# A change to a kernel

A Trainium2 kernel in raw Bass. Each change is traced through the code before it is run; then its result is given, and at the end why.

## The inputs

From the reference program:

~~~python
kernel_name = 'mk_hybrid_d1_jaxref_r4_4eb8dd'
~~~

The reference program's inputs, by name, type and shape:

~~~text
L0_attn_a_x: float32 [4, 1024, 256]
L0_attn_a_Wq: float32 [256, 256]
L0_attn_a_Wk: float32 [256, 256]
L0_attn_a_Wv: float32 [256, 256]
L0_attn_a_Wo: float32 [256, 256]
L0_attn_b_w_qkv: float32 [768, 256]
L0_attn_b_w_fc: float32 [256, 256]
L0_attn_b_b_fc: float32 [256]
L0_attn_b_gamma: float32 [256]
L0_attn_b_beta: float32 [256]
L0_ffn_norm_scale: float32 [256]
L0_ffn_gate_w: float32 [256, 8]
L0_ffn_gate_b: float32 [8]
L0_ffn_mlp1_w: float32 [8, 256, 1024]
L0_ffn_mlp1_b: float32 [8, 1024]
L0_ffn_mlp2_w: float32 [8, 512, 256]
L0_ffn_mlp2_b: float32 [8, 256]
~~~

## The kernel

This version passes the check below. Parts that the changes do not touch are left out, as marked.

~~~python
from contextlib import ExitStack
import concourse.bass as bass
from concourse import mybir
F32 = mybir.dt.float32
BF16 = mybir.dt.bfloat16
I32 = mybir.dt.int32
I16 = mybir.dt.int16
ALU = mybir.AluOpType
ACT = mybir.ActivationFunctionType
AX = mybir.AxisListType
P = 128
B, S, D = 4, 1024, 256
T = B * S
NT = T // P
KD = D // P
# ... lines 16 to 19 left out
QB = S // P
# ... lines 21 to 79 left out
def project_qkv(nc, mem, g, x_dram, qk_dram):
    CH = T // 512
    n = mem.sb("n", [P, 2, 4, D])
    nT = mem.sb("nT", [P, 2, KD, 512])
# ... lines 84 to 90 left out
    p_t = mem.ps("p_t", [P, KD, 512])
# ... lines 92 to 118 left out
    with nc.Block(no_gpsimd_drain=True) as block:
# ... lines 120 to 167 left out
        def _(act):
            def root(c, s):
                act.wait_ge(mv_done, c + 1)
                act.activation(std[:, s, :], mv[:, s, :, 1], ACT.Sqrt, bias=g["eps"][:, :]).then_inc(std_done, 1)
# ... lines 172 to 180 left out
            def turned(c, s):
                act.wait_ge(t_done, c + 1)
                act.copy(nT[:, s, 1, :], p_t[:, 1, :]).then_inc(nT1_done, 1)
# ... lines 184 to 187 left out
            act.activation(std[:, 0, 0:2], mv[:, 0, 0:2, 1], ACT.Sqrt, bias=g["eps"][:, :]).then_inc(std_front, 1)
            act.wait_ge(mv_done, 1)
            act.activation(std[:, 0, 2:4], mv[:, 0, 2:4, 1], ACT.Sqrt, bias=g["eps"][:, :]).then_inc(std_done, 1)
# ... lines 191 to 211 left out
        def _(dve):
# ... lines 213 to 256 left out
            def turned(c, s):
                dve.wait_ge(t_done, c + 1)
                dve.tensor_copy(nT[:, s, 0, :], p_t[:, 0, :]).then_inc(nT0_done, 1)
# ... lines 260 to 292 left out
        def _(pe):
            def turn(c, s):
                pe.wait_ge(n_done, c + 1)
                for k in range(KD):
                    for t in range(4):
                        mm = pe.transpose(p_t[:, k, t * P:(t + 1) * P], n[:, s, t, k * P:(k + 1) * P], g["ident"][:, :])
# ... lines 299 to 303 left out
            for half, ready in enumerate((n_front, n_done)):
                pe.wait_ge(ready, 1)
                for k in range(KD):
                    for t in (2 * half, 2 * half + 1):
                        mm = pe.transpose(p_t[:, k, t * P:(t + 1) * P], n[:, 0, t, k * P:(k + 1) * P], g["ident"][:, :])
# ... lines 309 to 324 left out
            def step(c, s, first, last):
                pe.wait_ge(nT0_done, c + 1)
                pe.wait_ge(nT1_done, c + 1)
                for m in range(4):
                    if not (first and s == 0 and m < 2):
                        pe.wait_ge(rest_done, 4 * c + m - 1)
                    for k in range(KD):
                        mm = pe.matmul(p_qk[:, m % 2, :], w3[:, m // 2, k, (m % 2) * P:(m % 2 + 1) * P],
                                       nT[:, s, k, :], start=(k == 0), stop=(k == KD - 1))
                    mm.then_inc(qk_done, 1)
                    first_scores(c, m)
                for half, (copied, done) in enumerate(((v0_copied, v0_done), (v1_copied, v1_done))):
# ... lines 337 to 340 left out
                    for t in range(2):
                        for k in range(KD):
                            mm = pe.matmul(p_v[:, half, t, :], nT[:, s, k, (2 * half + t) * P:(2 * half + t + 1) * P],
# ... lines 344 to 383 left out
def attend_a(nc, mem, g, qk_dram, o_dram):
# ... lines 385 to 395 left out
    OT = [mem.sb("OT", [P, 512])[:, :], g["xs"][:, :, :].rearrange("p s d -> p (s d)")]
# ... lines 397 to 424 left out
    with nc.Block(no_gpsimd_drain=True) as block:
# ... lines 426 to 479 left out
        def _(act):
# ... lines 481 to 489 left out
            def step(u, s):
                first = is_first(u)
                for i, (kb, h, n, a, b) in enumerate(steps):
# ... lines 493 to 495 left out
                    act.activation(weights(kb, slice(h, h + n), a, b),
                                   key_scores(u, i)[:, 0:n * (b - a)].rearrange("p (n w) -> p n w", n=n),
                                   ACT.Exp, scale=DK ** -0.5).then_inc(exp_done, 1)
# ... lines 499 to 538 left out
        def _(pe):
# ... lines 540 to 562 left out
            def scores_by_key(u, s, i):
# ... lines 564 to 566 left out
                elif i < RING and not is_first(u) or u < U - 1 and i >= RING:
# ... lines 568 to 595 left out
            def step(u, s):
# ... lines 597 to 600 left out
                for what in UNIT_ORDER if u < U - 1 else LAST_ORDER:
# ... lines 602 to 606 left out
                    elif what == "q":
# ... lines 608 to 610 left out
                        elif done < count:
                            scores_by_query(u + 2, (s + 2) % 3, k - NI)
                        done = min(done + 1, count)
                    elif int(what) < QB - 2:
                        values_of_pair(u, s, int(what))
                    elif not is_first(u):
# ... lines 617 to 623 left out
def out_rows(nc, mem, g, o_dram, t_dram, acc):
# ... lines 625 to 634 left out
    shift = mem.sb("shift", [P, NT])
# ... lines 636 to 640 left out
    p_t = mem.ps("p_t", [P, 2, 512])
# ... lines 642 to 648 left out
    n_done, t_done, added, tp_done, tT_done, l_done = (
# ... lines 650 to 661 left out
    def x_of(j):
        return g["X"][:, j, :]
# ... lines 664 to 671 left out
    with nc.Block(no_gpsimd_drain=True) as block:
        @block.sync
        def _(sp):
# ... lines 675 to 699 left out
            sp.dma_start(srep[:, :], g["scale"].partition_broadcast(P)).then_inc(c_in, 16)
# ... lines 701 to 712 left out
        def _(pe):
# ... lines 714 to 738 left out
            def turn(j):
                pe.wait_ge(t_done, j + 1)
                if j >= 2:
                    pe.wait_ge(tT_done, j - 1)
                for k in range(KD):
                    mm = pe.transpose(p_t[:, j % 2, k * P:(k + 1) * P], t_of(j)[:, k * P:(k + 1) * P], g["ident"][:, :])
                mm.then_inc(tp_done, 1)
            def logits(j):
                if j < NT - 2:
                    pe.wait_ge(tT_done, j + 1)
                else:
                    pe.wait_ge(tT_last, j - (NT - 2) + 1)
                if j == 0:
                    pe.wait_ge(c_in, 48)
                for k in range(KD):
                    mm = pe.matmul(p_l[:, E * j:E * (j + 1)], tT[:, j % 2, k * P:(k + 1) * P], gw[:, k, :],
                                   start=(k == 0), stop=(k == KD - 1), skip_group_check=True)
                mm.then_inc(l_done, 1)
            for j in range(STEPS):
# ... lines 758 to 765 left out
                if 0 <= j - 9 < NT:
                    logits(j - 9)
        @block.scalar
        def _(act):
# ... lines 770 to 774 left out
            def deviations(c):
                at = slice(GROUP * c, GROUP * (c + 1))
                act.wait_ge(mv_done, c + 1)
                act.activation(root[:, 0, at], g["mv"][:, at, 1], ACT.Sqrt, bias=g["eps"][:, :]).then_inc(root_done, 1)
                act.activation(root[:, 1, at], g["mv"][:, at, 1], ACT.Sqrt, bias=g["eps2"][:, :], scale=1.0 + EPS
                               ).then_inc(root_done, 1)
            def normal(j):
# ... lines 782 to 785 left out
                act.activation(n_of(j), x_of(j), ACT.Identity, scale=inv[:, 0, j:j + 1], bias=shift[:, j:j + 1]
                               ).then_inc(n_done, 1)
            def turned(j):
# ... lines 789 to 791 left out
                act.copy(tT[:, j % 2, :], p_t[:, j % 2, 0:D]).then_inc(tT_done, 1)
# ... lines 793 to 804 left out
        def _(dve):
# ... lines 806 to 819 left out
            def add(j):
                dve.wait_ge(px_done, j + 1)
                dve.tensor_tensor(x_of(j), p_x[:, j % 2, 0:D], x_of(j), ALU.add).then_inc(x_done, 1)
            def statistics(j):
                dve.wait_ge(x_done, j + 1)
                ins = dve.bn_stats(g["st6"][:, j, :], x_of(j))
# ... lines 826 to 832 left out
            def coefficients(c):
# ... lines 834 to 837 left out
                dve.scalar_tensor_tensor(out=shift[:, at], in0=g["mv"][:, at, 0], scalar=-1.0, in1=inv[:, 0, at],
                                         op0=ALU.mult, op1=ALU.mult).then_inc(coef_done, 1)
                dve.tensor_tensor(inv[:, 1, at], inv[:, 1, at], root[:, 0, at], ALU.mult).then_inc(coef_done, 1)
            def scaled(j):
                dve.wait_ge(n_done, j + 1)
                if j == 0:
                    dve.wait_ge(c_in, 48)
                if j >= T_GROUPS * GROUP:
                    dve.wait_ge(tp_done, j - T_GROUPS * GROUP + 1)
                    dve.wait_ge(t_out[j // GROUP % T_GROUPS], 16)
                dve.scalar_tensor_tensor(out=t_of(j), in0=n_of(j), scalar=inv[:, 1, j:j + 1],
                                         in1=srep[:, :], op0=ALU.mult, op1=ALU.mult).then_inc(t_done, 1)
            def add_normal(j):
                dve.tensor_tensor(x_of(j), x_of(j), n_of(j), ALU.add).then_inc(added_last, 1)
            for j in range(STEPS):
                if j < NT:
                    inverse_sums(j)
                if 0 <= j - 8 < NT:
                    scaled(j - 8)
# ... lines 857 to 867 left out
            for j in (NT - 2, NT - 1):
                dve.wait_ge(tp_done, j + 1)
                dve.wait_ge(l_done, j - 1)
                dve.tensor_copy(tT[:, j % 2, :], p_t[:, j % 2, 0:D]).then_inc(tT_last, 1)
        @block.gpsimd
        def _(pool):
            for j in range(HELD):
                pool.wait_ge(n_done, j + 1)
                pool.tensor_tensor(x_of(j), x_of(j), n_of(j), ALU.add).then_inc(added, 1)
def rank(nc, mem, g, t_dram, w_dram):
# ... lines 878 to 906 left out
    p_w = mem.ps("p_w", [P, 512])
# ... lines 908 to 917 left out
    with nc.Block(no_gpsimd_drain=True) as block:
# ... lines 919 to 931 left out
        def _(act):
# ... lines 933 to 935 left out
            act.copy(wT[:, :], p_w[0:Q, 0:P]).then_inc(wT_done, 1)
# ... lines 937 to 1045 left out
        def _(pe):
# ... lines 1047 to 1057 left out
            pe.transpose(p_w[0:Q, 0:P], w[:, :, :].rearrange("p r i -> p (r i)"), g["ident"][:, :]
# ... lines 1059 to 1088 left out
def gather_rows(pool, g, t_dram, j):
    pool.indirect_dma_start(out=g["xs"][:, j % 2, :], out_offset=None, in_=t_dram,
# ... lines 1091 to 1098 left out
def experts(nc, mem, g, t_dram, w_dram, acc, spent, ahead):
    ended = list(spent)
    del spent[:]
    xs, xs_in = g["xs"], g["xs_in"]
# ... lines 1103 to 1116 left out
    p_t = mem.ps("p_t", [P, 512])
    p_y = mem.ps("p_y", [P, 2, 512])
    y_out = mem.pool_dma_sem("y_out")
    tp_done, tT_done, g_done, l_done, glu_done, sig_done, lin_done, prod_done, hid_done, py_done, yb_done, y_done = (
        mem.sem(s) for s in ("tp_d", "tT_d", "g_d", "l_d", "glu_d", "sig_d", "lin_d", "prod_d", "hid_d", "py_d", "yb_d", "y_d"))
    copied_g, copied_l = (mem.sem(s) for s in ("copied_g", "copied_l"))
    with nc.Block(no_gpsimd_drain=True) as block:
# ... lines 1124 to 1154 left out
        def _(pe):
            pe.wait_ge(g["w_in"], 16 * (U + NT // 2))
            def rows(j, s, first):
                pe.wait_ge(xs_in[s], 8 * (j - s) + 16)
                if not first:
                    pe.wait_ge(tT_done, j)
                for k in range(KD):
                    mm = pe.transpose(p_t[:, k * P:(k + 1) * P], xs[:, s, k * P:(k + 1) * P], g["ident"][:, :])
# ... lines 1163 to 1186 left out
            def step(j, s, first, last):
# ... lines 1188 to 1190 left out
                pe.wait_ge(tT_done, j + 1)
# ... lines 1192 to 1204 left out
        def _(act):
            def rows(j, s, first):
# ... lines 1207 to 1209 left out
                act.copy(tT[:, s, :], p_t[:, 0:D]).then_inc(tT_done, 1)
# ... lines 1211 to 1218 left out
            def result(j, s, first):
# ... lines 1220 to 1223 left out
                act.activation(y[:, s, :], yb[:, s, :], ACT.Copy, scale=wt[:, bass.ds(j, 1)]).then_inc(y_done, 1)
            rows(0, 0, True)
            def step(j, s, first, last):
# ... lines 1227 to 1234 left out
                act.activation(sig[:, s, :], glu[:, s, :], ACT.Sigmoid, scale=ALPHA).then_inc(sig_done, 1)
# ... lines 1236 to 1239 left out
        def _(dve):
# ... lines 1241 to 1251 left out
            def step(j, s, first, last):
# ... lines 1253 to 1255 left out
                def bias(half):
# ... lines 1257 to 1259 left out
                dve.tensor_tensor(columns(glu), columns(p_g), bias(0), ALU.add).then_inc(g_read, 1)
# ... lines 1261 to 1265 left out
                dve.tensor_tensor(columns(lin), columns(p_l), bias(1), ALU.add).then_inc(l_read, 1)
# ... lines 1267 to 1272 left out
                dve.wait_ge(sig_done, j + 1)
                if not first:
                    dve.wait_ge(py_done, j - 1)
                dve.tensor_tensor(hid[:, s, :], lin[:, s, :], sig[:, s, :], ALU.mult).then_inc(hid_done, 1)
                if not (first and s == 0) and not last:
                    result(j - 1, 1 - s, even[0] if s == 1 else expert_of(j - 1), isinstance(j, int) and j < 3)
                even[0] = e
            in_turn(dve, step, 2)
            result(MT - 1, 0, even[0], False)
def layer_b(nc, mem, g, acc_in, t_dram, acc):
    SCALE = D ** -0.5
    Mw = mem.sb("Mw", [P, KD, D])
    Nw = mem.sb("Nw", [P, KD, D])
    bias = mem.sb("bias", [P, D])
    gam = mem.sb("gam", [P, D])
    bet = mem.sb("bet", [P, D])
    srep = mem.sb("srep", [P, D])
    gw = mem.sb("gw", [P, KD, E])
    nT = mem.sb("nT", [P, 2, KD, S])
    gT = mem.sb("gT", [P, KD, S])
    vsum = mem.sb("vsum", [P, 2, D])
    nsum = mem.sb("nsum", [P, 2, KD, 2])
    nsum_rep = mem.sb("nsum_rep", [P, KD, P])
    root = mem.sb("root", [P, 4, NT])
    inv = mem.sb("inv", [P, 4, NT])
    shift = mem.sb("shift", [P, 3, NT])
    small = mem.sb("small", [P, 2, 5])
    table = mem.sb("table", [P, 1])
    lift = mem.sb("lift", [P, QB // 2])
    lift_done, x_lifted, x_last = (mem.sem(s) for s in ("lift_d", "x_lifted", "x_last"))
    wn, wfT = square_weights(g)
    p_s = mem.ps("p_s", [P, 2, 2, 512])
    p_w = mem.ps("p_w", [P, 2, 512])
    p_t = mem.ps("p_t", [P, 2 * D])
    p_l, p_v = g["p_l"], p_t[:, 0:D]
    IT = 8
    HIDDEN = ({1: (0, 1), 2: (2, 3, 4), 3: (5, 6, 7)}, {1: (0, 1, 2, 3), 2: (4, 5, 6, 7)})
    RESIDUAL = ({2: (0, 1), 3: (2, 3, 4), 4: (5, 6, 7)}, {2: (0, 1, 2), 3: (3, 4, 5), 4: (6, 7)})
    SCALED = ({6: (0, 1), 7: (2, 3)}, {6: (0, 1)})
    c_in, = (mem.sem(s) for s in ("c_in",))
    x_in = [mem.sem(f"x_in{c}") for c in range(NT // 4)]
    ww_done, ww_read, w_done, wa_read, wd_read = (mem.sem(s) for s in ("ww_d", "ww_r", "w_d", "wa_r", "wd_r"))
    st_done, mv_done, root_done, inv_done, coef_done = (
        [mem.sem(f"{s}{i}") for i in range(3)] for s in ("st_d", "mv_d", "root_d", "inv_d", "coef_d"))
    n_done, nb_done, xb_done, hn_done, hg_done, x2_done, n2_done, xn_done, t_done = (
        mem.sem(s) for s in ("n_d", "nb_d", "xb_d", "hn_d", "hg_d", "x2_d", "n2_d", "xn_d", "t_d"))
    ns_done, pv_done, vs_done = (mem.sem(s) for s in ("ns_d", "pv_d", "vs_d"))
    s_done, m_done, e_done, rec_done, mul_done, h_done = (
        mem.sem(s) for s in ("s_d", "m_d", "e_d", "rec_d", "mul_d", "h_d"))
    tp_done, tT_done, l_done = (mem.sem(s) for s in ("tp_d", "tT_d", "l_d"))
    t_out = [mem.pool_dma_sem(f"t_out{s}") for s in range(2)]
    x_out = mem.pool_dma_sem("x_out")
    g["rows_out"] = [(t_out[s], 16 * (NT // 8)) for s in range(2)]
    g["sums_out"] = x_out, 16 * (NT // 4 + 1)
    def n_of(j):
        return g["R"][:, j % 16, :]
    def h_of(j):
        return g["R"][:, 16 + j % 16, :]
    def x_of(j):
# ... lines 1332 to 1341 stand in the diff
        if b < B - 1:
            return slice(QB * b, QB * (b + 1))
        at = QB * (B - 1) + QB // 2 * (b - B + 1)
        return slice(at, at + QB // 2)
    def unit_of(j):
        return j // QB if j < NT - QB // 2 else B
    def first_unit_of(j):
        return j // 4 if j < QB else j // QB + 1
    def t_of(j):
        return h_of(j) if j < NT // 2 else n_of(j)
    def t_at(c):
        return 16 + 4 * c if 4 * c < NT // 2 else 4 * c % 16
    with nc.Block(no_gpsimd_drain=True) as block:
        @block.sync
        def _(sp):
            def load(c):
                sp.dma_start(g["X"][:, 4 * c:4 * c + 4, :],
                             acc_in[4 * c * P:4 * (c + 1) * P, :].rearrange("(t p) d -> p t d", p=P)
                             ).then_inc(x_in[c], 16)
            load(0)
            load(1)
            for c in range(2, 4):
                load(c)
            sp.dma_start(bias[:, :], g["b_fc"].partition_broadcast(P)).then_inc(c_in, 16)
            sp.dma_start(bet[:, :], g["beta"].partition_broadcast(P)).then_inc(c_in, 16)
            sp.dma_start(gam[:, :], g["gamma"].partition_broadcast(P)).then_inc(c_in, 16)
            sp.dma_start(srep[:, :], g["scale"].partition_broadcast(P)).then_inc(c_in, 16)
            sp.dma_start(gw[:, :, :], g["gate_w"].rearrange("(k p) e -> p k e", p=P)).then_inc(c_in, 16)
            for c in range(4, NT // 4):
                if c == NT // 4 - 2:
                    sp.wait_ge(ww_done, 2 * KD)
                load(c)
            for c in range(NT // 4):
                rows = slice(4 * c * P, 4 * (c + 1) * P)
                sp.wait_ge(t_done, 4 * c + 4)
                sp.dma_start(t_dram[rows, :].rearrange("(t p) d -> p t d", p=P),
                             g["R"][:, t_at(c):t_at(c) + 4, :]).then_inc(t_out[c % 2], 16)
                if 4 * c < NT - QB:
                    sp.wait_ge(xn_done, 4 * c + 4)
                elif c == NT // 4 - 2:
                    sp.wait_ge(x_lifted, 4)
                else:
                    sp.wait_ge(x_last, 1)
                sp.dma_start(acc[rows, :].rearrange("(t p) d -> p t d", p=P),
                             g["X"][:, 4 * c:4 * c + 4, :]).then_inc(x_out, 16)
                if c == 1:
                    sp.dma_start(acc[T:T + P, :], g["X"][:, 0, :]).then_inc(x_out, 16)
        @block.gpsimd
        def _(pool):
            def add_bias(j):
                pool.wait_ge(w_done, IT * (j // QB) + 4)
                pool.tensor_tensor(n_of(j), n_of(j), bias[:, :], ALU.add).then_inc(nb_done, 1)
            def add_beta(j):
                pool.wait_ge(n_done, j + 1)
                pool.tensor_tensor(x_of(j), x_of(j), bet[:, :], ALU.add).then_inc(xb_done, 1)
            def times_gamma(j):
                pool.wait_ge(hn_done, j + 1)
                pool.tensor_tensor(h_of(j), h_of(j), gam[:, :], ALU.mult).then_inc(hg_done, 1)
            def add_normal(j):
                pool.wait_ge(n2_done, j + 1)
                pool.tensor_tensor(x_of(j), x_of(j), h_of(j), ALU.add).then_inc(xn_done, 1)
# ... lines 1403 to 1411 left out
                    for q in range(QB // 2):
                        add_beta(here + q)
                if b >= 1:
                    for q in range(QB):
                        times_gamma(back + q)
                if b < B:
                    for q in range(QB // 2, QB):
                        add_beta(here + q)
                if b + 1 < B:
                    for q in range(QB):
                        add_bias(front + q)
                if b >= 1:
                    for q in range(QB if b == B - 1 else 0 if b == B else QB - 2):
                        add_normal(back + q)
        @block.scalar
        def _(act):
            def deviations(i, b):
                act.wait_ge(mv_done[i], b + 1)
                at = unit(i, b)
                var = g[("mv", "mv2", "mv")[i]][:, at, 1]
                act.activation(root[:, i, at], var, ACT.Sqrt, bias=g["eps"][:, :]).then_inc(root_done[i], 1)
                if i == 2:
                    act.activation(root[:, 3, at], var, ACT.Sqrt, bias=g["eps2"][:, :], scale=1.0 + EPS
                                   ).then_inc(root_done[2], 1)
            def normal(j):
                act.wait_ge(coef_done[0], first_unit_of(j) + 1)
                if j >= 16:
                    act.wait_ge(h_done, j - 15)
                act.activation(n_of(j), x_of(j), ACT.Identity, scale=inv[:, 0, j:j + 1], bias=shift[:, 0, j:j + 1]
                               ).then_inc(n_done, 1)
            def turned(b, i):
                half, k = i // 2, i % 2
                act.wait_ge(w_done, IT * b + i + 1)
                if b >= 2:
                    act.wait_ge(s_done, QB * (b - 1))
                act.activation(nT[:, b % 2, k, half * 512:(half + 1) * 512], p_w[:, i % 2, :], ACT.Copy,
                               accum_out=nsum[:, b % 2, k, half:half + 1]).then_inc(wa_read, 1)
            def keys(b, i):
                half = (i - 4) // 2
                act.wait_ge(w_done, IT * b + i + 1)
                if b >= 1:
                    act.wait_ge(s_done, QB * (b - 1) + 4 * half + 4)
                act.copy(gT[:, 0, half * 512:(half + 1) * 512], p_w[:, 0, :]).then_inc(wa_read, 1)
            def exponential(j):
                s = j % 2
                act.wait_ge(m_done, j + 1)
                if j >= 2:
                    act.wait_ge(mul_done, j - 1)
                scores = p_s[:, s].rearrange("p a b -> p (a b)")
                act.activation(scores, scores, ACT.Exp, bias=small[:, s, 0:1], accum_out=small[:, s, 2:3]
                               ).then_inc(e_done, 1)
            def hidden_normal(j):
                act.wait_ge(coef_done[1], unit_of(j) + 1)
                act.activation(h_of(j), h_of(j), ACT.Identity, scale=inv[:, 1, j:j + 1], bias=shift[:, 1, j:j + 1]
                               ).then_inc(hn_done, 1)
            def second_normal(j):
                act.wait_ge(coef_done[2], 2 * (unit_of(j) + 1))
                act.activation(h_of(j), x_of(j), ACT.Identity, scale=inv[:, 2, j:j + 1],
# ... lines 1470 to 1477 stand in the diff
                for k in range(KD):
                    act.wait_ge(ww_done, 2 * i + k + 1)
                    act.activation(w[:, k, :], p_w[:, k, 0:D], ACT.Copy, scale=SCALE if i == 0 else 1.0
                                   ).then_inc(ww_read, 1)
            for half in range(2):
                deviations(0, half)
                for q in range(4):
                    normal(4 * half + q)
            for i in range(4):
                turned(0, i)
            keys(0, 4)
            keys(0, 6)
            for b in range(B):
                last, back, front = QB * (b - 2), QB * (b - 1), QB * (b + 1)
                for q in range(QB):
                    exponential(QB * b + q)
                    if q == 0:
                        if b >= 1:
                            keys(b, 6)
                        if b + 1 < B:
                            deviations(0, b + 2)
                    if q < 3 and b >= 2:
                        turned_rows(last // 2 + q + 1)
                    if q == 0 and b >= 1:
                        deviations(1, b - 1)
                    if b + 1 < B:
                        if q == 1:
                            for i in range(QB):
                                normal(front + i)
                        if q == 2 or q == 3:
                            turned(b + 1, 2 * q - 4)
                            turned(b + 1, 2 * q - 3)
                        if q == 5:
                            keys(b + 1, 4)
                    if b >= 1:
                        early = 0 if b < B - 1 else 1
                        if q in HIDDEN[early]:
                            for i in HIDDEN[early][q]:
                                hidden_normal(back + i)
                        if q == 5 - early:
                            deviations(2, b - 1)
                        if 6 - early <= q < 8 - early:
                            for i in range(4):
                                second_normal(back + 4 * (q - 6 + early) + i)
                        if q == 7 and b < B - 1:
                            turned_rows(back // 2)
            last, back = QB * (B - 2), QB * (B - 1)
            deviations(1, B - 1)
            turned_rows(last // 2)
            deviations(1, B)
            for i in range(4):
                hidden_normal(back + i)
            turned_rows(last // 2 + 1)
            for i in range(4, QB):
# ... lines 1532 to 1544 stand in the diff
            second_normal(back + 5)
            turned_rows(back // 2 + 1)
            second_normal(back + 6)
# ... lines 1548 to 1553 stand in the diff
                ins = dve.bn_stats(g["st6"][:, j, :], row)
                if j == unit(i, (first_unit_of(j), unit_of(j), unit_of(j))[i]).stop - 1:
                    ins.then_inc(done, 1)
            def first_statistics(j):
                dve.wait_ge(x_in[j // 4], 16)
                statistics(0, j, x_of(j), st_done[0])
            def moments(i, b):
                dve.wait_ge(st_done[i], b + 1)
                at = unit(i, b)
                for j in range(at.start, at.stop):
                    ins = dve.bn_aggr(g[("mv", "mv2", "mv")[i]][:, j, :], g["st6"][:, j, :])
                ins.then_inc(mv_done[i], 1)
            def coefficients(i, b):
                at = unit(i, b)
                if i < 2:
                    dve.wait_ge(root_done[i], b + 1)
                    dve.reciprocal(inv[:, i, at], root[:, i, at]).then_inc(inv_done[i], 1)
                else:
                    dve.wait_ge(root_done[2], 2 * b + 2)
                    dve.reciprocal(inv[:, 2:4, at], root[:, 2:4, at]).then_inc(inv_done[2], 1)
                dve.wait_ge(inv_done[i], b + 1)
                if i == 2:
                    dve.tensor_tensor(inv[:, 3, at], inv[:, 3, at], root[:, 2, at], ALU.mult).then_inc(coef_done[2], 1)
                dve.scalar_tensor_tensor(out=shift[:, i, at], in0=g[("mv", "mv2", "mv")[i]][:, at, 0], scalar=-1.0,
                                         in1=inv[:, i, at], op0=ALU.mult, op1=ALU.mult).then_inc(coef_done[i], 1)
            def column_sums(b):
                dve.wait_ge(wa_read, 6 * b + 4)
                if b >= 1:
                    dve.wait_ge(pv_done, b)
                dve.tensor_tensor(nsum_rep[:, :, :], nsum[:, b % 2, :, 0:1].to_broadcast([P, KD, P]),
                                  nsum[:, b % 2, :, 1:2].to_broadcast([P, KD, P]), ALU.add).then_inc(ns_done, 1)
            def keys(b, i):
                half = (i - 4) // 2
                dve.wait_ge(w_done, IT * b + i + 1)
                if b >= 1:
                    dve.wait_ge(s_done, QB * (b - 1) + 4 * half + 4)
                dve.tensor_copy(gT[:, 1, half * 512:(half + 1) * 512], p_w[:, 1, :]).then_inc(wd_read, 1)
            def value_sum(b):
                dve.wait_ge(pv_done, b + 1)
                dve.tensor_copy(vsum[:, b % 2, :], p_v).then_inc(vs_done, 1)
            def maximum(j):
                s = j % 2
                dve.wait_ge(s_done, j + 1)
                dve.tensor_reduce(small[:, s, 0:1], p_s[:, s], AX.XY, ALU.max, negate=True).then_inc(m_done, 1)
            def inverse_sum(j):
                s = j % 2
                dve.wait_ge(e_done, j + 1)
                dve.reciprocal(small[:, s, 3:4], small[:, s, 2:3]).then_inc(rec_done, 1)
            def weight_sum(j):
                s = j % 2
                dve.wait_ge(rec_done, j + 1)
                dve.tensor_tensor(small[:, s, 4:5], small[:, s, 2:3], small[:, s, 3:4], ALU.mult).then_inc(mul_done, 1)
            def attended(j):
                b = j // QB
                dve.wait_ge(mul_done, j + 1)
                dve.wait_ge(nb_done, j + 1)
                dve.wait_ge(vs_done, b + 1)
                if j >= 16:
                    dve.wait_ge(tp_done, (j - 16) // 2 + 1)
# ... lines 1613 to 1618 left out
            def residual(j):
                dve.wait_ge(hg_done, j + 1)
                dve.wait_ge(xb_done, j + 1)
                dve.tensor_tensor(x_of(j), h_of(j), x_of(j), ALU.add).then_inc(x2_done, 1)
            def residual_statistics(j):
                dve.wait_ge(x2_done, j + 1)
                statistics(2, j, x_of(j), st_done[2])
            def scaled(j):
                dve.wait_ge(n2_done, j + 1)
                if j < NT // 2:
                    dve.wait_ge(xn_done, j + 1)
                dve.scalar_tensor_tensor(out=t_of(j), in0=h_of(j), scalar=inv[:, 3, j:j + 1],
                                         in1=srep[:, :], op0=ALU.mult, op1=ALU.mult).then_inc(t_done, 1)
# ... lines 1632 to 1644 left out
            for b in range(B):
                last, back, front = QB * (b - 2), QB * (b - 1), QB * (b + 1)
                for q in range(QB):
                    j = QB * b + q
                    maximum(j)
                    if j >= 1:
                        inverse_sum(j - 1)
                    if q == 0:
                        if b >= 1:
                            keys(b, 7)
                    if q == 1:
                        if b + 1 < B:
                            coefficients(0, b + 2)
                        if b >= 1:
                            coefficients(1, b - 1)
                    early = 0 if b < B - 1 else 1
                    tiles = RESIDUAL[early].get(q, ()) if b >= 1 else ()
                    for i in tiles:
                        residual(back + i)
                    if j >= 1:
                        weight_sum(j - 1)
                    for i in tiles:
                        residual_statistics(back + i)
                    if early and q == 4:
                        moments(2, b - 1)
                    if q >= 5 and b + 2 < B:
                        for i in ((0, 1, 2), (3, 4, 5), (6, 7))[q - 5]:
                            first_statistics(front + QB + i)
                    if j >= 1:
                        attended(j - 1)
                    if b + 1 < B:
                        if q == 4:
                            column_sums(b + 1)
                        if q == 6:
                            keys(b + 1, 5)
                            value_sum(b + 1)
                    if q == 7 and b + 2 < B:
                        moments(0, b + 3)
                    if j >= 1:
                        attended_statistics(j - 1)
                    if b >= 1:
                        if q == 0:
                            moments(1, b - 1)
                        if q == 0 and b >= 2:
                            for i in range(4, QB):
                                scaled(last + i)
                        if q == 4 and not early:
                            moments(2, b - 1)
                        if q == 5:
                            coefficients(2, b - 1)
                            if early:
                                moments(1, b)
                        for i in SCALED[early].get(q, ()):
                            scaled(back + i)
            last, back = QB * (B - 2), QB * (B - 1)
            inverse_sum(NT - 1)
            weight_sum(NT - 1)
            attended(NT - 1)
            attended_statistics(NT - 1)
            moments(1, B)
            coefficients(1, B - 1)
            scaled(last + 2)
            coefficients(1, B)
            for i in range(3, 6):
# ... lines 1709 to 1725 stand in the diff
            scaled(back + 1)
            residual_statistics(back + 6)
            residual(back + 7)
            scaled(back + 2)
            residual_statistics(back + 7)
            moments(2, B)
            scaled(back + 3)
            coefficients(2, B)
            for i in range(4, QB):
                scaled(back + i)
            rows = slice(NT - QB // 2, NT)
            dve.tensor_tensor(g["X"][:, rows, :], g["X"][:, rows, :], g["R"][:, rows, :], ALU.add).then_inc(x_last, 1)
        @block.tensor
        def _(pe):
            def wait_read(b, i):
                if i in (5, 7):
                    pe.wait_ge(wd_read, 2 * b + (1 if i == 5 else 2))
                else:
                    pe.wait_ge(wa_read, 6 * b + (i + 1 if i < 5 else 6))
            def free(b, i):
                if i >= 2:
                    wait_read(b, i - 2)
                elif b >= 1:
                    wait_read(b - 1, IT - 2 + i)
            def turn(b, i):
                half, k = i // 2, i % 2
                free(b, i)
                pe.wait_ge(n_done, QB * b + 4 * half + 4)
                for c in range(4):
                    mm = pe.transpose(p_w[:, i % 2, c * P:(c + 1) * P],
                                      n_of(QB * b + 4 * half + c)[:, k * P:(k + 1) * P], g["ident"][:, :])
                mm.then_inc(w_done, 1)
            def keys(b, i):
                ko, half = i % 2, (i - 4) // 2
                free(b, i)
                wait_read(b, 3)
                for k in range(KD):
                    mm = pe.matmul(p_w[:, i % 2, :], Mw[:, k, ko * P:(ko + 1) * P],
                                   nT[:, b % 2, k, half * 512:(half + 1) * 512], start=(k == 0), stop=(k == KD - 1))
                mm.then_inc(w_done, 1)
            def value_sum(b):
                pe.wait_ge(ns_done, b + 1)
                if b >= 1:
                    pe.wait_ge(vs_done, b)
                if b >= 3:
                    pe.wait_ge(tT_done, QB // 2 * (b - 2))
                for k in range(KD):
                    mm = pe.matmul(p_v, nsum_rep[:, k, :], Nw[:, k, :], start=(k == 0), stop=(k == KD - 1),
                                   skip_group_check=True)
                mm.then_inc(pv_done, 1)
            def scores(j):
                b, q = j // QB, j % QB
                if q % 4 == 0:
                    wait_read(b, 4 + q // 2)
                    wait_read(b, 5 + q // 2)
                if j >= 2:
                    pe.wait_ge(e_done, j - 1)
                for half in range(2):
                    for k in range(KD):
                        mm = pe.matmul(p_s[:, j % 2, half, :], gT[:, k, q * P:(q + 1) * P],
                                       nT[:, b % 2, k, half * 512:(half + 1) * 512], start=(k == 0), stop=(k == KD - 1))
# ... lines 1787 to 1795 stand in the diff
                    pe.wait_ge(t_done, j + i + 1)
                    for k in range(KD):
                        mm = pe.transpose(turned_in(p)[:, (2 * i + k) * P:(2 * i + k + 1) * P],
                                          t_of(j + i)[:, k * P:(k + 1) * P], g["ident"][:, :])
                mm.then_inc(tp_done, 1)
            def logits(j):
                p = j // 2
                pe.wait_ge(tT_done, p + 1)
                for i in range(2):
                    for k in range(KD):
                        mm = pe.matmul(p_l[:, E * (j + i):E * (j + i + 1)],
                                       turned_to(p)[:, (2 * i + k) * P:(2 * i + k + 1) * P], gw[:, k, :],
                                       start=(k == 0), stop=(k == KD - 1), skip_group_check=True)
                mm.then_inc(l_done, 1)
            pe.wait_ge(g["wb_in"], 64)
            for i in range(2):
                if i:
                    pe.wait_ge(ww_read, 2)
                for k in range(KD):
                    for e in range(KD):
                        lhs = wn[e][:, 2 * i, k * P:(k + 1) * P]
                        rhs = wn[e][:, 1, :] if i == 0 else wfT[:, e, :]
                        mm = pe.matmul(p_w[:, k, 0:D], lhs, rhs, start=(e == 0), stop=(e == KD - 1))
                    mm.then_inc(ww_done, 1)
            pe.wait_ge(ww_read, 4)
            for i in range(4):
                turn(0, i)
            for i in range(4, IT):
                keys(0, i)
            value_sum(0)
            pe.wait_ge(c_in, 80)
            for b in range(B):
                last, back = QB * (b - 2), QB * (b - 1)
                for q in range(QB):
                    scores(QB * b + q)
                    if b >= 2 and q < 4:
                        logits(last + 2 * q)
                        if q < 3:
                            turn_rows(last + 2 * q + 2)
                    if b + 1 < B:
                        if q == 2 or q == 3:
                            turn(b + 1, 2 * q - 4)
                            turn(b + 1, 2 * q - 3)
                        if q >= 4:
                            keys(b + 1, q)
                        if q == 5:
                            value_sum(b + 1)
# ... lines 1843 to 1858 stand in the diff
    g["maskb"] = mem.sb("maskb", [P, P], BF16)
    g["beforem"] = mem.sb("beforem", [P, P], BF16)
    g["onesb"] = mem.sb("onesb", [P, P], BF16)
    g["minusb"] = mem.sb("minusb", [P, P], BF16)
    g["ones"] = mem.sb("ones", [P, E * NT])
    g["eps"] = mem.sb("eps", [P, 1])
    g["eps2"] = mem.sb("eps2", [P, 1])
    g["rev"] = mem.sb("rev", [P, E], BF16)
    g["ramp"] = mem.sb("ramp", [P, P], BF16)
    g["code"] = mem.sb("code", [P, 2 * NT], I16)
    g["marks"] = g["code"][:, :].bitcast(BF16)
    g["spare"] = mem.sb("spare", [P, MT])
    g["set_done"], g["ident_done"], g["eps_done"] = (mem.sem(s) for s in ("set_done", "ident_done", "eps_done"))
def first_constants(pool, g):
    done = 0
    def made(ins):
        nonlocal done
        done += 1
        ins.then_inc(g["set_done"], 1)
    made(pool.memset(g["ident"][:, :], 0.0))
    pool.memset(g["eps"][:, :], EPS).then_inc(g["eps_done"], 1)
    made(pool.memset(g["identb"][:, :], 0.0))
    made(pool.memset(g["maskb"][:, :], 0.0))
    pool.wait_ge(g["set_done"], done)
    pool.affine_select(out=g["ident"][:, :], in_=g["ident"][:, :], compare_op=ALU.not_equal, fill=1.0, base=0,
                       pattern=[[-1, P]], channel_multiplier=1).then_inc(g["ident_done"], 1)
    pool.affine_select(out=g["identb"][:, :], in_=g["identb"][:, :], compare_op=ALU.not_equal, fill=1.0, base=0,
                       pattern=[[-1, P]], channel_multiplier=1).then_inc(g["ident_done"], 1)
    pool.affine_select(out=g["maskb"][:, :], in_=g["maskb"][:, :], compare_op=ALU.is_ge, fill=NEG, base=0,
                       pattern=[[-1, P]], channel_multiplier=1)
def later_constants(pool, g):
    pool.memset(g["minusb"][:, :], -1.0)
    for name, value in (("beforem", -1.0), ("onesb", 1.0),
                        ("ones", 1.0), ("eps2", EPS * EPS)):
        pool.memset(g[name][:, :], value).then_inc(g["set_done"], 1)
    pool.wait_ge(g["set_done"], 3 + 4)
    pool.affine_select(out=g["beforem"][:, :], in_=g["beforem"][:, :], compare_op=ALU.is_ge, fill=0.0, base=0,
                       pattern=[[-1, P]], channel_multiplier=1)
    for name, base, by_row, step, count in (("rev", E, 0, -1, E), ("ramp", 0, 0, 1, P), ("spare", T, 1, 0, MT)):
        pool.iota(g[name][:, :], pattern=[[step, count]], base=base, channel_multiplier=by_row,
                  allow_small_or_imprecise_dtypes=True)
    pool.iota(g["code"][:, :], pattern=[[P, 2 * NT]], base=2 * P * 2 * NT, channel_multiplier=1)
def program(nc, a, out):
    g = dict(a)
    qk_dram = nc.dram_tensor("qk_parts", [2, U, 3 * DK, HG, S], BF16).ap()
    o_dram = nc.dram_tensor("o_rows", [U, P, S], F32).ap()
    t_dram = nc.dram_tensor("t_rows", [T, D], F32).ap()
    w_dram = nc.dram_tensor("pick_weights", [2 * T, 1], F32).ap()
    x_dram = nc.dram_tensor("x_rows", [T + P, D], F32).ap()
    with ExitStack() as whole:
        keep = Mem(nc, whole)
        g["X"] = keep.sb("X", [P, NT, D])
        g["st6"] = keep.sb("st6", [P, NT, 6])
        g["mv"] = keep.sb("mv_all", [P, NT, 2])
        g["mv2"] = keep.sb("mv2_all", [P, NT, 2])
        g["VW"] = keep.sb("values_then_w1", [P, U, QB * HG * PAD])
        g["V"] = g["VW"][:, :, :].rearrange("p u (k h c) -> p u k h c", h=HG, c=PAD)
        g["w1"] = g["VW"][:, :, :].rearrange("p (e k) n -> p e k n", k=KD)
        g["xs"] = keep.sb("xs", [P, 2, D])
# ... lines 1918 to 1958 left out
def laid_out(inputs):
# ... lines 1960 to 1966 left out
    return {
# ... lines 1968 to 1971 left out
        "scale": v["ffn_norm_scale"], "gate_w": v["ffn_gate_w"], "gate_b": v["ffn_gate_b"],
# ... lines 1973 to 1987 left out
~~~

## The check

Each version is built for the chip and then run in the instruction-level simulator with its race detector on. The run must end, and the outputs must be finite and agree with the reference within bounds. A version can fail by a data race, a semaphore race, a deadlock, NaN or inf, wrong values, a read of memory that it has not written, or a refusal by the build. The simulator fills memory that was never written with NaN and refuses most reads of bytes that still belong to an earlier tile. The race detector takes semaphore waits and drains, with what follows from them, as order. Queue order serves between TensorE's matmuls and transposes, except in the row-tile case below; on another engine it does not order a compute instruction's write after an earlier compute instruction's read, whatever the distance. It also counts as data races, when nothing orders them, two engines on one PSUM bank and 32-partition quadrant, reads included; two matmuls from different row tiles of one tiling mode into one bank and quadrant; and two Pool instructions in which different Q7 cores both read or both write the same 16 partitions, the cores being counted from each operand's start partition. A wait on an engine's compute instruction covers its earlier compute instructions. Most reads of SBUF or PSUM bytes last written under another tensor's name are refused, padding included.

## Change 1, to the kernel above

~~~diff
--- before.py
+++ after.py
@@ -1332,10 +1332,16 @@
         return g["X"][:, j, :]
     def turned_in(p):
         k = p - (NT - QB) // 2
-        return p_t[:, :] if k < 0 else p_s[:, k // 2, k % 2, :]
+        if k < 0:
+            return p_w[:, 0, :] if k in (-3, -1) else p_t[:, :]
+        return p_s[:, k // 2, k % 2, :]
     def turned_to(p):
         k = p - (NT - QB) // 2
-        return g["xs"][:, :, :].rearrange("p s d -> p (s d)") if k < 0 else gT[:, k // 2, k % 2 * 512:(k % 2 + 1) * 512]
+        if k < -3:
+            return g["xs"][:, :, :].rearrange("p s d -> p (s d)")
+        if k < 0:
+            return nT[:, 0, (k + 3) // 2, (k + 3) % 2 * 512:((k + 3) % 2 + 1) * 512]
+        return gT[:, k // 2, k % 2 * 512:(k % 2 + 1) * 512]
     def unit(i, b):
         if i == 0:
             return slice(4 * b, 4 * b + 4) if b < 2 else slice(QB * (b - 1), QB * b)
@@ -1470,8 +1476,10 @@
                                bias=shift[:, 2, j:j + 1]).then_inc(n2_done, 1)
             def turned_rows(p):
                 act.wait_ge(tp_done, p + 1)
-                if 1 <= p < (NT - QB) // 2:
+                if 1 <= p < (NT - QB) // 2 - 3:
                     act.wait_ge(l_done, p)
+                elif p < (NT - QB) // 2:
+                    act.wait_ge(s_done, NT - QB)
                 act.copy(turned_to(p), turned_in(p)).then_inc(tT_done, 1)
             act.activation(table[:, :], g["eps"][:, :], ACT.Sqrt)
             for i, w in enumerate((Mw, Nw)):
@@ -1532,13 +1540,9 @@
                 hidden_normal(back + i)
             turned_rows(last // 2 + 2)
             deviations(2, B - 1)
+            turned_rows(last // 2 + 3)
             for i in range(4):
                 second_normal(back + i)
-            turned_rows(last // 2 + 3)
-            act.wait_ge(lift_done, 1)
-            for i in range(4):
-                act.activation(x_of(back + i), x_of(back + i), ACT.Identity, scale=lift[:, i:i + 1],
-                               bias=shift[:, 2, back + i:back + i + 1]).then_inc(x_lifted, 1)
             turned_rows(back // 2)
             deviations(2, B)
             second_normal(back + 4)
@@ -1548,6 +1552,10 @@
             second_normal(back + 7)
             turned_rows(back // 2 + 2)
             turned_rows(back // 2 + 3)
+            act.wait_ge(lift_done, 1)
+            for i in range(4):
+                act.activation(x_of(back + i), x_of(back + i), ACT.Identity, scale=lift[:, i:i + 1],
+                               bias=shift[:, 2, back + i:back + i + 1]).then_inc(x_lifted, 1)
         @block.vector
         def _(dve):
             def statistics(i, j, row, done):
@@ -1709,17 +1717,18 @@
                 scaled(last + i)
             for i in range(4):
                 residual(back + i)
+                if i == 1:
+                    scaled(last + 6)
+                    scaled(last + 7)
                 if i:
                     residual_statistics(back + i - 1)
             residual_statistics(back + 3)
             moments(2, B - 1)
-            scaled(last + 6)
-            scaled(last + 7)
             residual(back + 4)
+            residual_statistics(back + 4)
             coefficients(2, B - 1)
+            residual(back + 5)
             dve.tensor_scalar(lift[:, :], inv[:, 2, unit(2, B - 1)], 1.0, None, ALU.add).then_inc(lift_done, 1)
-            residual_statistics(back + 4)
-            residual(back + 5)
             scaled(back)
             residual_statistics(back + 5)
             residual(back + 6)
@@ -1787,9 +1796,12 @@
                 mm.then_inc(s_done, 1)
             def turn_rows(j):
                 p = j // 2
-                if p >= (NT - QB) // 2:
+                k = p - (NT - QB) // 2
+                if k >= 0:
                     pe.wait_ge(e_done, NT)
-                elif p >= 1:
+                elif k >= -2:
+                    pe.wait_ge(tT_done, p - 1)
+                elif k < -3 and p >= 1:
                     pe.wait_ge(tT_done, p)
                 pe.wait_ge(vs_done, min(j // QB + 3, B))
                 for i in range(2):
@@ -1843,16 +1855,22 @@
                     if 1 <= b < B - 1 and q == 7:
                         turn_rows(back)
             last, back = QB * (B - 2), QB * (B - 1)
-            for i in range(0, QB, 2):
-                if i:
-                    logits(last + i - 2)
-                turn_rows(last + i)
-            logits(last + QB - 2)
-            for i in range(0, QB, 2):
-                turn_rows(back + i)
-                if i:
-                    logits(back + i - 2)
-            logits(NT - 2)
+            turn_rows(last)
+            logits(last)
+            turn_rows(last + 2)
+            turn_rows(last + 4)
+            logits(last + 2)
+            logits(last + 4)
+            turn_rows(last + 6)
+            logits(last + 6)
+            turn_rows(back)
+            logits(back)
+            turn_rows(back + 2)
+            turn_rows(back + 4)
+            logits(back + 2)
+            turn_rows(back + 6)
+            logits(back + 4)
+            logits(back + 6)
 def constants(mem, g):
     g["ident"] = mem.sb("ident", [P, P])
     g["identb"] = mem.sb("identb", [P, P], BF16)
~~~

### Trace

1. Hunks, in order. Constants: NT=32, QB=8, B=4, KD=2, (NT-QB)//2=12.
 - `turned_in`: p=9 and p=11 go to `p_w[:, 0, :]`; other p<12 stay in `p_t`.
 - `turned_to`: p=9, 10, 11 go to `nT[:, 0, ...]`; p<9 stays in `xs`.
 - `turned_rows` (ACT): the `l_done` wait is now for 1<=p<9; an `elif p < 12` waits `s_done` >= 24.
 - ACT tail: `turned_rows(last // 2 + 3)` moves before `second_normal`; the `lift_done` wait and the four in-place writes of X move to the end.
 - DVE tail: `scaled(22)` and `scaled(23)` move earlier; the `back + 4` and `back + 5` work is reordered around `coefficients(2, 3)` and `lift`.
 - `turn_rows` (PE): new `tT_done` waits by k.
 - PE tail: new order of `turn_rows` and `logits`.

2. PSUM inputs. Is `p_w[:, 0, :]` free when PE transposes p=9 into it? Its last users are `keys(3, 6)` on PE and the ACT copy behind it. `scores(28)` runs `wait_read(3, 6)`, that is `wa_read` >= 24, earlier in PE's stream, so that read is complete. For p=11, k=-1 gives `tT_done` >= 10, which means p=9 has been copied out. For p=10 in `p_t`, `tT_done` >= 9 covers p=8. For p=8, k=-4 gives `tT_done` >= 8. The value sums held in `p_t` are covered by `vs_done` >= 4. Four 128-column transposes fill the 512 fp32 columns, one bank, so every byte that ACT reads is written.

3. SBUF destinations. The slices are `nT[:, 0, 0, 0:512]`, `nT[:, 0, 0, 512:1024]` and `nT[:, 0, 1, 0:512]`, all distinct and in bounds. Half 0 of `nT` was last read by the scores of b=2, which end at `s_done`=24, so the new wait covers p=9..11. For p=8, `l_done` >= 8 means the p=7 logits have read `xs`.

4. Which p values reach each arm of the new condition?
   `if 1 <= p < (NT - QB) // 2 - 3:` takes p=1..8.
   `elif p < (NT - QB) // 2:` takes p=9, 10, 11, and also p=0, because 0 fails `1 <= p` and passes `p < 12`. Before the change p=0 had no wait beyond `tp_done`. It now executes `act.wait_ge(s_done, 24)`.

5. When does ACT call `turned_rows(0)`? The loop has `if q == 7 and b < B - 1: turned_rows(back // 2)` under `if b >= 1`. With b=1, back = 8*(1-1) = 0, so the call is made at b=1, q=7. ACT has by then issued `exponential(8 * 1 + 7)` = `exponential(15)` and nothing for j=16, so `e_done` can reach at most 16.

6. Can `s_done` reach 24 while ACT waits there? It is incremented once per `scores(j)`, so 24 needs `scores(23)`. Each has `if j >= 2: pe.wait_ge(e_done, j - 1)`:
   - `scores(16)` needs `e_done` >= 15, which is met.
   - `scores(17)` needs 16, which is met after `exponential(15)`.
   - `scores(18)` needs 17, which needs `exponential(16)`.

   `exponential(16)` is the first ACT instruction of b=2, q=0, behind the blocked wait on the same in-order stream. `s_done` therefore stops at 18 at most. No other engine increments `e_done`, and `s_done` has its only printed increment in PE's `scores`.

7. Could the first wait, `tp_done` >= 1, hide this? PE issues `turn_rows(0)` at b=1, q=7. There p=0 and k=-12, and `k < -3 and p >= 1` is false, so there is no `tT_done` wait. It needs `vs_done` >= 3 and `t_done` >= 2. DVE gives the latter in `scaled(0)` and `scaled(1)` at b=1, q=6, through SCALED[0], and `value_sum(2)` comes at q=6 of b=1. Whether or not that wait is met, ACT cannot pass the `s_done` wait that follows. The cycle is ACT on `s_done` >= 24, and PE at `scores(18)` on `e_done` >= 17.

8. ACT tail, taken alone. `turned_rows(11)` needs `t_done` >= 24, given by `scaled(22)` and `scaled(23)`, now behind `residual(25)`. That needs `hg_done` fed by `hidden_normal(25)`, which is earlier on ACT. `second_normal(24)` needs `coef_done[2]` >= 8, and DVE reaches it without any later ACT work. No second cycle appears here.

9. Lifted writes. Is the in-place write of X[24..27] ordered after the `second_normal` reads on the same ACT queue? `turned_rows(12)` and `turned_rows(13)` now lie between. They wait on `tp_done` 13 and 14, hence on `t_done` 26 and 28, hence on `n2_done` 28, so the reads are complete. The DVE statistics that read those rows precede `lift_done`. The sync engine waits on `x_lifted` >= 4 before its store, and no printed compute wait needs that store.

10. PE tail. `turn_rows(28)` before `logits(26)` needs `t_done` >= 30. That comes from `second_normal(29)`, which precedes `turned_rows(13)` on ACT, so this order would also run through.

11. Weighing. The bank and buffer moves are ordered, and the tail orders contain no cycle. The one fault is that the `elif` also catches p=0, which puts a wait for the third batch's scores into ACT's stream at the end of the second batch. It holds on every schedule and is met long before the tail. The expected result is a hang: ACT, PE and the engines behind them stop for ever.

Verdict before the run: it deadlocks (chance of passing: 2 in 100).

### Result

The version deadlocked.

~~~text
DeadlockException: Deadlock detected!
simulate(): machine quiescent with 41 timeline(s) still parked — deadlock:
  core 0 I-13361: parked on SemWait { wait: SyncWait { sync_type: semaphore, id: 119, ant_name: Some("b_t_d"), wait_mode: sem_ge_imm, wait_value: Some(12), wait_reg: None }, receive_overhead_ns: 0 }
  core 0 I-13508: parked on SemWait { wait: SyncWait { sync_type: semaphore, id: 124, ant_name: Some("b_hn_d"), wait_mode: sem_ge_imm, wait_value: Some(9), wait_reg: None }, receive_overhead_ns: 35 }
  core 0 I-13828: parked on SemWait { wait: SyncWait { sync_type: semaphore, id: 160, ant_name: Some("b_s_d"), wait_mode: sem_ge_imm, wait_value: Some(24), wait_reg: None }, receive_overhead_ns: 8 }
[cut]
~~~

## Trying a fix

Steps 4 to 6 found it: the park on `b_s_d` at 24 is `turned_rows(0)`'s new wait; `b_t_d` 12 (sync, c=2) and `b_hn_d` 9 (`times_gamma(8)`) follow from it. The message is cut there. The `elif` must exclude p=0.

~~~diff
--- before.py
+++ after.py
@@ -1479,5 +1479,5 @@
                 if 1 <= p < (NT - QB) // 2 - 3:
                     act.wait_ge(l_done, p)
-                elif p < (NT - QB) // 2:
+                elif 1 <= p < (NT - QB) // 2:
                     act.wait_ge(s_done, NT - QB)
                 act.copy(turned_to(p), turned_in(p)).then_inc(tT_done, 1)
~~~

With p=0 excluded, only p=9 to 11 wait for `s_done` 24, and ACT reaches those after `exponential(31)`, so the count is already reachable. No wait for p=0 existed before the change, and none is needed for the first use of `xs` here. The remaining risk is a race in the tail that the hang hid: the `p_w` bank, the `nT` slices and the late lift each have an ordering wait, so a pass is expected. Chance of passing: 90 in 100.

The patched version passed the check.

The run confirms the cure: the hang is gone and nothing else of the change is given up; the patched version was not run on a chip. No hunk was tested alone. The forecast's "No wait for p=0 existed" is false: `act.wait_ge(tp_done, p + 1)` did. A first arm of `p < (NT - QB) // 2 - 3` would serve too, since its wait for `l_done` >= 0 is always met.

## Why change 1 failed

The deciding rule comes from the code: a wait must not depend on work queued behind it. Before the change, `1 <= p` with no second arm left the first row pair to its transposes alone. A chip would hang too, since each engine follows its own instruction stream and the Trainium skill's page "Debugging Trainium Hangs" names unsatisfiable semaphore waits as a cause.

The trace in hindsight. The forecast was right, and by the real cause; steps 4 to 6 decided it. Step 7 is false where it places PE at `scores(18)`: PE stops earlier, at `logits(0)` after `scores(16)`, on `tT_done` >= 1, which the blocked `turned_rows(0)` alone would give. So `s_done` stops at 17, within the bound of 18 that step 6 gives. The trace named no second fault. The patched version keeps the bank, buffer and tail moves of steps 2, 3 and 8 to 10, so its pass settles those doubts for the simulator, for the hunks taken together.

To carry over. When a conditional wait is split into arms, run every index through the new conditions, the first one included, and compare the awaited count with what can be reached at the place where that index is called in the engine's stream.
